# A change to a kernel

A Trainium2 kernel in raw Bass. Each change is traced through the code before it is run; then its result is given, and at the end why.

## The inputs

From the reference program:

~~~python
kernel_name = 'mk_perceiver_d2_seqx_r8_b15bf7'
~~~

The reference program's inputs, by name, type and shape:

~~~text
x: float32 [1, 64, 128]
ctx_1024: float32 [1, 6272, 128]
L0_xattn_Wq: float32 [128, 128]
L0_xattn_bq: float32 [128]
L0_xattn_Wk: float32 [128, 128]
L0_xattn_bk: float32 [128]
L0_xattn_Wv: float32 [128, 128]
L0_xattn_bv: float32 [128]
L0_xattn_Wo: float32 [128, 128]
L0_xattn_bo: float32 [128]
L0_attn_Wq: float32 [16, 64, 128]
L0_attn_bq: float32 [16, 64]
L0_attn_Wk: float32 [16, 64, 128]
L0_attn_bk: float32 [16, 64]
L0_attn_Wv: float32 [16, 64, 128]
L0_attn_bv: float32 [16, 64]
L0_attn_proj: float32 [1024, 128]
L0_ffn_router_w: float32 [128, 8]
L0_ffn_w1: float32 [8, 128, 128]
L0_ffn_w2: float32 [8, 128, 128]
L0_ffn_shared_gate_up: float32 [128, 256]
L0_ffn_shared_down: float32 [128, 128]
L0_ffn_shared_gate_w: float32 [128, 1]
L1_xattn_Wq: float32 [128, 128]
L1_xattn_bq: float32 [128]
L1_xattn_Wk: float32 [128, 128]
L1_xattn_bk: float32 [128]
L1_xattn_Wv: float32 [128, 128]
L1_xattn_bv: float32 [128]
L1_xattn_Wp: float32 [128, 128]
L1_xattn_bp: float32 [128]
L1_xattn_q_gamma: float32 [8]
L1_xattn_q_beta: float32 [8]
L1_xattn_k_gamma: float32 [8]
L1_xattn_k_beta: float32 [8]
L1_attn_qkv_w: float32 [384, 128]
L1_attn_qkv_b: float32 [384]
L1_attn_proj_w: float32 [128, 128]
L1_attn_proj_b: float32 [128]
L1_ffn_gate_w: float32 [128, 32]
L1_ffn_shared_gate_w: float32 [128, 256]
L1_ffn_shared_up_w: float32 [128, 256]
L1_ffn_shared_down_w: float32 [256, 128]
L1_ffn_routed_gate_w: float32 [32, 128, 256]
L1_ffn_routed_up_w: float32 [32, 128, 256]
L1_ffn_routed_down_w: float32 [32, 256, 128]
~~~

## The kernel

This version passes the check below. Parts that the changes do not touch are left out, as marked.

~~~python
from contextlib import ExitStack
import numpy as np
import concourse.bass as bass
from concourse import mybir
F32 = mybir.dt.float32
F32R = mybir.dt.float32r
U32 = mybir.dt.uint32
ALU = mybir.AluOpType
ACT = mybir.ActivationFunctionType
AX = mybir.AxisListType.X
P = 128
T = 64
D = 128
S = 6272
H = 16
DH = D // H
# ... lines 17 to 21 left out
BT = 4
NB = -(-NT // BT)
CW = BT * P
AUG = DH + 1
SH = 16
SD = 64
NP_ = SH // 2
E0, E1 = 8, 32
F0, F1 = 128, 256
EW = 3 * F1
# ... lines 32 to 36 left out
CTX_PIECES = [0, 512, 1536, 3072, 4608, S]
MAXN = 2 * NB
# ... lines 39 to 44 stand in the diff
    l, g = divmod(G, NG)
    return l * (NB + (NG - 1) * MAXN) + (NB + (g - 1) * MAXN if g else 0)
def width(c):
    return min(CW, S - c * CW)
def tiles(i):
# ... lines 50 to 55 stand in the diff
        ("w1", P, (E0 + 2) * F0), ("w2", P, E0 * D), ("sdown0", P, D), ("router0", P, E0 + 1)]
CONST = [("ident", P, P), ("avg", P, P), ("sel", P, 2 * AUG), ("fold", P, T), ("hmask", QROWS, HG),
         ("headmask", P, H), ("causal", P, T), ("iota", P, E1), ("cos", T, DH), ("sin", T, DH),
         ("qgb", QROWS, 2), ("kgb", P, 2), ("x", T, D)]
ROWS = [("bv0", T, D), ("bo0", T, D), ("bv1", T, D), ("bp1", T, D), ("bproj1", T, D), ("bqkv1", T, 3 * D)]
SMALL1 = [("wv1", P, D), ("wp1", P, D), ("wproj1", P, D), ("gate1", P, E1)]
RAW1 = [("wk1", P, D), ("wq1", P, D), ("cen", P, P), ("cen3", P, NG * QROWS), ("bk1", P, 1), ("bq1x3", QROWS, NG)]
TAIL1 = [("wqkv1", P, 3 * D), ("sgu1", P, 2 * F1), ("sdown1", P, 2 * D)]
# ... lines 64 to 67 left out
assert (E1 - NEAR) * EW <= words("early") + words("late")
def perceiver(nc, ctxT, packs, experts, out):
    with ExitStack() as ctx:
        def sb(name, shape, dt=F32):
            return ctx.enter_context(nc.sbuf_tensor(name, shape, dt))
        def sem(name):
            return ctx.enter_context(nc.semaphore(name))
        ps = ctx.enter_context(nc.psum_tensor("ps", [P, 8, 512], F32))
        arena = sb("arena", [P, 3 * S])
        ctx_sb, khi, klo = arena[:, 0:S], arena[:, S:2 * S], arena[:, 2 * S:3 * S]
        kst = sb("kst", [P, 2, S], F32R)
        qst = sb("qst", [P, NG, GQ], F32R)
        vaug = sb("vaug", [P, NT, H, AUG])
        prob = sb("prob", [P, 2, BT * GQ])
        w0 = sb("w0", [P, words("early") + words("late")])
        consts = sb("consts", [P, words("const")])
        rows = sb("rows", [T, words("rows")])
        small1 = sb("small1", [P, words("small1")])
# ... lines 86 to 91 stand in the diff
        yT2 = sb("yT2", [P, 2 * T])
        attT = sb("attT", [P, T])
        avsb = sb("avsb", [P, GQ])
        eps_col = sb("eps_col", [P, 1])
        mx = sb("mx", [P, 2, NB])
        mneg = sb("mneg", [P, 2])
        mhl = sb("mhl", [P, 2, 2])
        st6 = sb("st6", [T, 6])
        mv = sb("mv", [T, 2])
        lnv = sb("lnv", [T, 1])
        rstd = sb("rstd", [T, 1])
        stat = sb("stat", [P, 4 * 16])
        idx8 = sb("idx8", [P, 8], U32)
        view = {}
# ... lines 106 to 113 left out
        ident = view["ident"]
        yT = yT2[:, 0:T]
        x = view["x"]
        flat = prob.rearrange("p a b -> p (a b)")
        q_a, q_b = scratch[:, 0:256], scratch[:, 256:512]
        sa_q, sa_k, sa_s = flat[:, 0:1024], flat[:, 1024:1536], flat[:, 1536:2048]
        sa_pT, sa_v = flat[:, 0:1024], scratch[:, 0:1024]
        s1_qkv, s1_r = scratch[0:T, 0:3 * D], scratch[0:T, 3 * D:7 * D]
        SL = (E0 + 2) // 2
        f0_sig, f0_h, f0_hT = (flat[:, k * SL * F0:(k + 1) * SL * F0] for k in range(3))
# ... lines 124 to 132 stand in the diff
        in_ctx = [sem(f"in_ctx{i}") for i in range(len(CTX_PIECES) - 1)]
        in_stack = [[sem(f"in_stack{s}{k}") for k in range(len(KC))] for s in range(2)]
        in_exp = [sem(f"in_exp{i}") for i in range(3)]
        zeroed = sem("zeroed")
        v_ones = sem("v_ones")
        ones_set = sem("ones_set")
        k_proj = sem("k_proj")
        k_full = sem("k_full")
        k_split = sem("k_split")
        k_sq = sem("k_sq")
# ... lines 143 to 149 stand in the diff
        max_made = sem("max_made")
        max_read = sem("max_read")
        shift_cols = sem("shift_cols")
        shift_rows = sem("shift_rows")
        shift_ready = sem("shift_ready")
        scores_done = sem("scores_done")
        exp_done = sem("exp_done")
        av_done = sem("av_done")
        acc_copied = sem("acc_copied")
# ... lines 159 to 166 stand in the diff
            return once[name]
        block = ctx.enter_context(nc.Block())
        @block.sync
        def _(sp):
# ... lines 171 to 174 left out
            def stack(l, g, k):
                G = NG * l + g
                b0, b1 = KC[k]
                a, b = b0 * CW, min(b1 * CW, S)
                sp.wait_ge(k_split, l * NB + min(b1, NB))
                if G >= 2:
                    sp.wait_ge(scores_done, NB * (G - 2) + b1)
                for r, src in ((0, khi), (1, khi), (2, klo)):
# ... lines 183 to 210 left out
            load_experts(1, NEAR, E1)
# ... lines 212 to 222 left out
            sp.wait_ge(ev("out_ready"), 1)
            sp.dma_start(out, x).then_inc(out_stored, 16)
            sp.wait_ge(out_stored, 16)
        @block.gpsimd
        def _(pool):
            nc.gpsimd.memset(vaug[:, :, :, DH], 1.0).then_inc(v_ones, 1)
            pool.wait_ge(v_ones, 1)
# ... lines 230 to 248 stand in the diff
            def link(ins):
                n[0] += 1
                ins.then_inc(act_step, 1)
                act.wait_ge(act_step, n[0])
            nc.scalar.preload_act_table_set("natural_log_exp_and_others")
# ... lines 254 to 259 left out
            def keys0(c):
                a, b = c * CW, c * CW + width(c)
                act.wait_ge(k_proj, c + 1)
# ... lines 263 to 274 stand in the diff
                        v = (c - 1) % 2
                        a, b = (c - 1) * CW, (c - 1) * CW + width(c - 1)
                        act.wait_ge(k_var, c)
                        link(nc.scalar.activation(khi[:, a:b], ps[:, 2 + v, 0:b - a], ACT.Ln, bias=eps_col[:, 0:1]))
                        nc.scalar.activation(khi[:, a:b], khi[:, a:b], ACT.Exp, scale=-0.5).then_inc(k_rstd, 1)
                    key_step[0] = c + 1
            def exps(l):
                for g in range(NG):
                    for i in range(NB):
# ... lines 284 to 288 left out
                        b0 = 2 * (B % 2)
                        nc.scalar.activation(prob[:, B % 2, 0:w],
# ... lines 291 to 299 stand in the diff
            for c in range(-KEYS_AHEAD, NB):
                if c + KEYS_AHEAD < NB:
# ... lines 302 to 304 left out
            exps(0)
            act.wait_ge(ev("l1_weights"), 1)
# ... lines 307 to 322 stand in the diff
            nc.scalar.activation(stat[:, 10:11], ps[:, 6, E0:E0 + 1], ACT.Tanh, scale=0.5).then_inc(ev("ffn0_exp"), 1)
            act.wait_ge(ev("ffn0_hidden"), 1)
# ... lines 325 to 333 stand in the diff
            for c in range(NB):
                v_out(1, c)
            exps(1)
            norm_std("ln4")
# ... lines 338 to 347 stand in the diff
            def link(ins):
                n[0] += 1
                ins.then_inc(dve_step, 1)
                dve.wait_ge(dve_step, n[0])
# ... lines 352 to 364 stand in the diff
                qv = q_b[0:QROWS, :].rearrange("p (g q) -> p g q", g=NG)
                for h in range(HG):
                    last = V.tensor_scalar(qst[0:QROWS, :, h * T:(h + 1) * T], qv, view["hmask"][:, h:h + 1], None, ALU.mult)
                last.then_inc(q_ready, 1)
            def max_chunk(G, m):
                k, p = m // 2, m % 2
                dve.wait_ge(max_made, max_count(G) + m + 1)
                V.reduce_max(mx[:, p, k:k + 1], ps[:, 4 + m % 2, 0:width(k)], AX).then_inc(max_read, 1)
            def max_pair(G, k):
                dve.wait_ge(max_made, max_count(G) + k + 1)
                b0 = 4 + 2 * (k % 2)
                V.tensor_reduce(mx[:, :, k], ps[:, b0:b0 + 2, 0:width(k)], AX, ALU.max).then_inc(max_read, 1)
            def shift(G):
                dve.wait_ge(max_read, max_count(G + 1))
                link(V.tensor_reduce(mneg[:, :], mx[:, :, :], AX, ALU.max))
                link(V.tensor_scalar(mneg[:, :], mneg[:, :], -1.0, None, ALU.mult))
                link(V.tensor_copy(mhl[:, :, 0].bitcast(F32R), mneg[:, :]))
                V.tensor_tensor(mhl[:, :, 1].bitcast(F32R), mneg[:, :], mhl[:, :, 0], ALU.subtract).then_inc(shift_cols, 1)
# ... lines 383 to 385 left out
            def copy_acc(G):
                dve.wait_ge(av_done, NB * (G + 1))
                if G >= 1:
# ... lines 389 to 402 stand in the diff
                dve.wait_ge(k_full, c + 1)
                V.scalar_tensor_tensor(klo[:, a:b], ps[:, c % 2, 0:width(c)], view["bk0"], khi[:, a:b],
                                       ALU.add, ALU.subtract).then_inc(k_split, 1)
            def cross(l):
                G0 = NG * l
                for k in range(NB):
                    if l == 0 and k + KEYS_AHEAD < NB:
                        split(k + KEYS_AHEAD)
# ... lines 411 to 415 left out
                for g in range(NG):
                    for i in range(NB):
# ... lines 418 to 427 left out
                        if G == 0 and i == 1:
# ... lines 429 to 434 stand in the diff
                            V.tensor_copy(wq1c[:, :], ps[:, 7, 0:NG * QROWS]).then_inc(ev("l1_weights"), 1)
                copy_acc(G0 + NG - 1)
            def cross_out(l, bv, bo, tag):
                dve.wait_ge(o_ready, NG * (l + 1))
                o = ps[0:T, 7, 0:H * AUG].rearrange("p (h a) -> p h a", a=AUG)
                link(V.reciprocal(stat[0:T, 0:H], o[:, :, DH]))
                att = y[:, :].rearrange("p (h a) -> p h a", a=DH)
                link(V.tensor_tensor(att, o[:, :, 0:DH], stat[0:T, 0:H].unsqueeze(2).to_broadcast([T, H, DH]), ALU.mult))
                V.tensor_tensor(y[:, :], y[:, :], bv, ALU.add).then_inc(ev(f"{tag}_att"), 1)
                link(V.tensor_tensor(x, x, bo, ALU.add))
                dve.wait_ge(ev(f"{tag}_attps"), 1)
                V.tensor_copy(attT[:, :], ps[:, 6, 0:T]).then_inc(ev(f"{tag}_attT"), 1)
                dve.wait_ge(ev(f"{tag}_proj"), 1)
                link(V.tensor_tensor(x, ps[0:T, 6, 128:256], x, ALU.add))
            def softmax(tag, bnk):
                s3 = sa_s[:].rearrange("p (j k) -> p j k", k=T)
                mask = view["causal"].unsqueeze(1).to_broadcast([P, 8, T])
                dve.wait_ge(ev(f"{tag}_scores"), 1)
                link(V.tensor_tensor(s3, ps[:, bnk, :].rearrange("p (j k) -> p j k", k=T), mask, ALU.add))
                link(V.tensor_reduce(stat[:, 0:8], s3, AX, ALU.max))
                V.tensor_tensor(s3, s3, stat[:, 0:8].unsqueeze(2).to_broadcast([P, 8, T]),
                                ALU.subtract).then_inc(ev(f"{tag}_shifted"), 1)
                dve.wait_ge(ev(f"{tag}_exp"), 1)
                link(V.tensor_reduce(stat[:, 8:16], s3, AX, ALU.add))
                link(V.reciprocal(stat[:, 8:16], stat[:, 8:16]))
                V.tensor_tensor(s3, s3, stat[:, 8:16].unsqueeze(2).to_broadcast([P, 8, T]),
                                ALU.mult).then_inc(ev(f"{tag}_probs"), 1)
# ... lines 462 to 469 left out
            split(0)
            split(1)
            dve.wait_ge(ev("q0_ps"), 1)
            link(V.tensor_tensor(q_a[0:QROWS, :].rearrange("p (g q) -> p g q", g=NG),
                                 ps[0:QROWS, 6, 256:256 + NG * T].rearrange("p (g q) -> p g q", g=NG),
                                 view["bq0x3"].unsqueeze(2).to_broadcast([QROWS, NG, T]), ALU.add))
            stack_queries()
            for c in range(2, KEYS_AHEAD):
                split(c)
# ... lines 479 to 481 left out
            norm("ln1")
# ... lines 483 to 485 left out
            for hh in range(2):
                r = slice(64 * hh, 64 * hh + 64)
                V.tensor_tensor(q3[r, :, r], ps[r, 4, :].rearrange("p (j q) -> p j q", q=T),
# ... lines 489 to 497 stand in the diff
            dve.wait_ge(ev("sa0_proj"), 1)
            link(V.scalar_tensor_tensor(x, ps[0:T, 7, 0:D], SD ** -0.5, x, ALU.mult, ALU.add))
            norm("ln2", 2)
            dve.wait_ge(ev("ffn0_logits"), 1)
            lg = stat[:, 16:16 + E0]
            link(V.tensor_copy(lg, ps[:, 6, 0:E0]))
            link(V.max(stat[:, 24:32], lg))
            V.tensor_scalar(stat[:, 8:9], stat[:, 24:25], -1.0, None, ALU.mult).then_inc(ev("ffn0_negmax"), 1)
            link(V.max_index(idx8[:, :], stat[:, 24:32], lg))
            link(V.tensor_copy(stat[:, 32:34], idx8[:, 0:2]))
            link(V.tensor_scalar(stat[:, 40:48], view["iota"][:, 0:E0], stat[:, 32:33], None, ALU.is_equal))
            link(V.scalar_tensor_tensor(stat[:, 40:48], view["iota"][:, 0:E0], stat[:, 33:34], stat[:, 40:48],
                                        ALU.is_equal, ALU.add))
            dve.wait_ge(ev("ffn0_exp"), 1)
            link(V.reciprocal(stat[:, 9:10], stat[:, 9:10]))
            wt = stat[:, 56:56 + SL]
            V.scalar_tensor_tensor(wt[0:T, :], stat[0:T, 0:SL], stat[0:T, 9:10], stat[0:T, 40:40 + SL],
                                   ALU.mult, ALU.mult)
            V.scalar_tensor_tensor(wt[T:P, 0:E0 - SL], stat[T:P, SL:E0], stat[T:P, 9:10], stat[T:P, 40 + SL:48],
                                   ALU.mult, ALU.mult)
            V.tensor_scalar(wt[T:P, SL - 2:SL - 1], stat[T:P, 10:11], 0.5, 0.5, ALU.mult, ALU.add)
            dve.wait_ge(ev("ffn0_sig"), 1)
            link(V.tensor_scalar(f0_sig[:], f0_sig[:], 0.5, 0.5, ALU.mult, ALU.add))
            hid = ps[:, 4:6, :].rearrange("p a b -> p (a b)")
            link(V.tensor_tensor(f0_h[:], hid[:, 0:SL * F0], f0_sig[:], ALU.mult))
            up = slice((SL - 1) * F0, SL * F0)
            shared = slice((SL - 2) * F0, (SL - 1) * F0)
            link(V.tensor_tensor(f0_h[T:P, shared], hid[T:P, up], f0_h[T:P, shared], ALU.mult))
            h3 = f0_h[:].rearrange("p (s f) -> p s f", f=F0)
# ... lines 527 to 541 stand in the diff
                                 bq1c[0:QROWS, :].unsqueeze(2).to_broadcast([QROWS, NG, T]), ALU.add))
            V.tensor_tensor(q_b[0:QROWS, :], q_a[0:QROWS, :], q_a[0:QROWS, :], ALU.mult).then_inc(ev("q1_sq"), 1)
            dve.wait_ge(ev("q1_std"), 1)
            link(V.tensor_tensor(q_a[0:QROWS, :], q_a[0:QROWS, :], q_b[0:QROWS, :], ALU.mult))
# ... lines 546 to 552 stand in the diff
            dve.wait_ge(ev("sa1_qkv"), 1)
            link(V.tensor_tensor(s1_qkv, ps[0:T, 4, 0:3 * D], view["bqkv1"], ALU.add))
            qk = s1_qkv[:, 0:2 * D].rearrange("p (h a) -> p h a", a=DH)
# ... lines 556 to 558 left out
            V.tensor_tensor(r1, qk, view["cos"].unsqueeze(1).to_broadcast([T, 2 * H, DH]), ALU.mult)
            V.tensor_tensor(r2[:, :, 0:half], qk[:, :, half:DH],
                            view["sin"][:, 0:half].unsqueeze(1).to_broadcast([T, 2 * H, half]), ALU.mult)
            link(V.tensor_tensor(r2[:, :, half:DH], qk[:, :, 0:half],
                                 view["sin"][:, half:DH].unsqueeze(1).to_broadcast([T, 2 * H, half]), ALU.mult))
            V.tensor_tensor(s1_r[:, 0:2 * D], s1_r[:, 0:2 * D], s1_r[:, 2 * D:4 * D], ALU.add).then_inc(ev("sa1_rope"), 1)
            link(V.tensor_tensor(x, x, view["bproj1"], ALU.add))
            dve.wait_ge(ev("sa1_qkT"), 1)
            V.tensor_copy(attT[:, :], ps[:, 7, 0:T])
            V.tensor_tensor(sa_q[:].rearrange("p (h k) -> p h k", k=T),
                            ps[:, 7, T:2 * T].unsqueeze(1).to_broadcast([P, H, T]),
                            view["headmask"].unsqueeze(2).to_broadcast([P, H, T]), ALU.mult).then_inc(ev("sa1_qk"), 1)
# ... lines 571 to 574 left out
            V.tensor_copy(attT[:, :], ps[:, 6, 0:T]).then_inc(ev("sa1_oTs"), 1)
            dve.wait_ge(ev("sa1_proj"), 1)
            link(V.tensor_tensor(x, ps[0:T, 6, 128:256], x, ALU.add))
            norm("ln5")
            dve.wait_ge(ev("ffn1_logits"), 1)
            lg = stat[0:T, 16:16 + E1]
            link(V.tensor_copy(lg, ps[0:T, 6, 0:E1]))
# ... lines 582 to 640 stand in the diff
                    for i in range(len(in_ctx)):
                        if CTX_PIECES[i] <= a < CTX_PIECES[i + 1]:
                            pe.wait_ge(in_ctx[i], 16)
                if c >= 2:
                    pe.wait_ge(k_split if l == 0 else k_sq, c - 1)
                one(ps[:, c % 2, 0:width(c)], w, ctx_sb[:, a:b]).then_inc(k_proj, 1)
            def var_chunk(c):
                a, b = c * CW, c * CW + width(c)
                pe.wait_ge(k_sq, c + 1)
                if c >= 2:
                    pe.wait_ge(k_rstd, c - 1)
                one(ps[:, 2 + c % 2, 0:width(c)], view["avg"], khi[:, a:b]).then_inc(k_var, 1)
            def v_chunk(l, c, w):
                if c >= 2:
                    pe.wait_ge(v_set, l * NB + c - 1)
                for t in range(tiles(c)):
                    for hh in range(2):
                        a = (BT * c + t) * P + 64 * hh
                        last = one(ps[64 * hh:64 * hh + 64, 2 + c % 2, t * D:(t + 1) * D], ctx_sb[:, a:a + 64], w)
                last.then_inc(v_proj, 1)
            def stack_there(G, k):
                for j, (b0, b1) in enumerate(KC):
                    if b0 == k:
                        pe.wait_ge(in_stack[G % 2][j], 48 * (G // 2 + 1))
            def max_scores(G, k, p, bnk):
                a, b = k * CW, k * CW + width(k)
                return one(ps[:, bnk, 0:width(k)], qst[:, G % NG, p * P:(p + 1) * P], kst[:, G % 2, a:b])
# ... lines 668 to 681 left out
            def shift(G):
                pe.wait_ge(shift_cols, G + 1)
                for p in range(2):
                    last = one(ps[QROWS:KROWS, 7, 256 + p * P:256 + (p + 1) * P], mhl[:, p, :], ident)
                last.then_inc(shift_rows, 1)
            def scores(G, i):
# ... lines 688 to 697 left out
            def weighted(G, i):
# ... lines 699 to 703 left out
                for t in range(tiles(i)):
                    for p in range(2):
                        h = HG * g + 2 * p
                        last = one(ps[32 * t:32 * t + 2 * AUG, 6, p * P:(p + 1) * P],
# ... lines 708 to 711 left out
            def gather(G):
                g = G % NG
                pe.wait_ge(acc_copied, G + 1)
                for h in range(HG):
                    c = (HG * g + h) * AUG
                    last = one(ps[0:T, 7, c:c + AUG], avsb[:, h * T:(h + 1) * T],
                               view["sel"][:, (h % 2) * AUG:(h % 2 + 1) * AUG])
                last.then_inc(o_ready, 1)
            def cross(l):
# ... lines 721 to 724 left out
                for g in range(NG):
                    G = G0 + g
                    for i in range(NB):
                        n = LEAD + 2 * (g * NB + i)
                        scores(G, i)
# ... lines 730 to 741 left out
                        if G == 0 and i == 0:
                            pe.wait_ge(in_pack["raw1"], 16)
                            one(ps[:, 7, 0:D], view["wk1"], view["cen"])
                            one(ps[:, 7, D:D + 1], view["cen"], view["bk1"])
                            one(ps[0:QROWS, 7, D + 1:D + 1 + NG], view["cen"][0:QROWS, 0:QROWS],
                                view["bq1x3"]).then_inc(ev("l1_wkps"), 1)
                        if G == 0 and i == 3:
                            pe.wait_ge(ev("l1_wk"), 1)
                            one(ps[:, 7, 0:NG * QROWS], view["wq1"], view["cen3"]).then_inc(ev("l1_wqps"), 1)
                weighted(G0 + NG - 1, NB - 1)
                gather(G0 + NG - 1)
            def cross_out(w, tag):
                pe.wait_ge(ev(f"{tag}_att"), 1)
                nc.tensor.transpose(ps[:, 6, 0:T], y[:, :], ident[0:T, 0:T]).then_inc(ev(f"{tag}_attps"), 1)
                pe.wait_ge(ev(f"{tag}_attT"), 1)
                one(ps[0:T, 6, 128:256], attT[:, :], w).then_inc(ev(f"{tag}_proj"), 1)
            def turn_probs(tag, steps=0):
                pe.wait_ge(ev(f"{tag}_probs"), 1)
                pt = ps[0:T, 4:6, :].rearrange("p a b -> p (a b)")
# ... lines 761 to 767 stand in the diff
            pe.wait_ge(in_pack["early"], 16)
# ... lines 769 to 771 left out
            for g in range(NG):
                last = one(ps[0:QROWS, 6, 256 + g * T:256 + (g + 1) * T], view["wq0x3"][:, g * QROWS:(g + 1) * QROWS], yT[:, :])
# ... lines 774 to 785 left out
            pe.wait_ge(v_set, NB)
# ... lines 787 to 802 stand in the diff
            last.then_inc(ev("sa0_scores"), 1)
# ... lines 804 to 845 stand in the diff
            pe.wait_ge(ev("q1_sq"), 1)
            one(ps[0:QROWS, 6, 256:256 + NG * T], view["avg"][0:QROWS, 0:QROWS], q_b[0:QROWS, :]).then_inc(ev("q1_var"), 1)
            pe.wait_ge(k_rstd, NB)
# ... lines 849 to 859 left out
            yT_of("ln4")
            pe.wait_ge(in_pack["tail1"], 16)
            one(ps[0:T, 4, 0:3 * D], yT[:, :], view["wqkv1"]).then_inc(ev("sa1_qkv"), 1)
            pe.wait_ge(ev("sa1_rope"), 1)
            for k in range(2):
                last = nc.tensor.transpose(ps[:, 7, k * T:(k + 1) * T], s1_r[:, k * D:(k + 1) * D], ident[0:T, 0:T])
            last.then_inc(ev("sa1_qkT"), 1)
            pe.wait_ge(ev("sa1_qk"), 1)
            for hh in range(2):
                last = one(ps[64 * hh:64 * hh + 64, 6, :], attT[:, :], sa_q[:, hh * 512:(hh + 1) * 512])
            last.then_inc(ev("sa1_scores"), 1)
            turn_probs("sa1")
            for h in range(H):
                hh, j = h // 8, h % 8
                last = one(ps[0:T, 7, h * DH:(h + 1) * DH], sa_pT[0:T, j * P + hh * T:j * P + hh * T + T],
# ... lines 875 to 877 left out
            nc.tensor.transpose(ps[:, 6, 0:T], y[:, :], ident[0:T, 0:T]).then_inc(ev("sa1_oT"), 1)
            pe.wait_ge(ev("sa1_oTs"), 1)
# ... lines 880 to 917 stand in the diff
    same = (head[:, None] == head[None, :]).astype(np.float32) / DH
    cen = np.eye(P, dtype=np.float32) - same
    c["ident"] = np.eye(P, dtype=np.float32)
# ... lines 921 to 925 left out
    c["fold"] = (np.arange(P)[:, None] % T == np.arange(T)[None, :]).astype(np.float32)
# ... lines 927 to 930 left out
    c["iota"] = np.tile(np.arange(E1, dtype=np.float32), (P, 1))
# ... lines 932 to 940 left out
def _layout(i):
# ... lines 942 to 948 left out
    for n, m in (("wqa", "Wq"), ("wka", "Wk"), ("wva", "Wv")):
        a[n] = i["L0_attn_" + m].reshape(SH * SD, D).T
# ... lines 951 to 967 left out
    a["kgb"] = np.stack([np.tile(i["L1_xattn_k_gamma"], H), np.tile(i["L1_xattn_k_beta"], H)], axis=1)
# ... lines 969 to 997 left out
~~~

## The check

Each version is built for the chip and then run in the instruction-level simulator with its race detector on. The run must end, and the outputs must be finite and agree with the reference within bounds. A version can fail by a data race, a semaphore race, a deadlock, NaN or inf, wrong values, a read of memory that it has not written, or a refusal by the build. The simulator fills memory that was never written with NaN and refuses most reads of bytes that still belong to an earlier tile. The race detector takes semaphore waits and drains, with what follows from them, as order. Queue order serves between TensorE's matmuls and transposes, except in the row-tile case below; on another engine it does not order a compute instruction's write after an earlier compute instruction's read, whatever the distance. It also counts as data races, when nothing orders them, two engines on one PSUM bank and 32-partition quadrant, reads included; two matmuls from different row tiles of one tiling mode into one bank and quadrant; and two Pool instructions in which different Q7 cores both read or both write the same 16 partitions, the cores being counted from each operand's start partition. A wait on an engine's compute instruction covers its earlier compute instructions. Most reads of SBUF or PSUM bytes last written under another tensor's name are refused, padding included.

## Change 1, to the kernel above

~~~diff
--- before.py
+++ after.py
@@ -39,6 +39,10 @@
 LEAD = 4
 KEYS_AHEAD = 6
 SHIFT_AT = NB - LEAD // 2
+STEPS = NB + 1
+DONE = {"out": 2, "ln1": 3, "qk": 5, "v": 7, "probs": 7, "z": 8, "ln2": 9, "ffn": 12, "h": 13, "ln3": STEPS}
+ACT_DONE = {"ln1": 2, "v": 5, "exp": 5, "ln2": 8, "ffn": 9, "ln3": 13}
+HI_DONE = {"scores": 3, "z": 6, "h": 10, "y": 11}
 def v_schedule(c):
     return range(min(NB, max(0, c - 2) + max(0, c - 11)), min(NB, max(0, c - 1) + max(0, c - 10)))
 def max_count(G):
@@ -50,6 +54,7 @@
     return min(BT, NT - i * BT)
 def max_stream(G0, a, b):
     return [(G0 + 1 + n // MAXN, n % MAXN) for n in range(a, min(b, (NG - 1) * MAXN))]
+HE_CHUNKS = [(0, 2), (2, 8), (8, 16), (16, 24), (24, E1)]
 EARLY = [("wk0", P, D), ("wv0", P, D), ("bk0", P, 1), ("wq0x3", P, NG * QROWS), ("bq0x3", QROWS, NG), ("wo0", P, D)]
 LATE = [("wqa", P, SH * SD), ("wka", P, SH * SD), ("wva", P, SH * SD), ("proja", P, NP_ * D),
         ("bqa", P, NP_), ("bka", P, NP_), ("bva", P, SH),
@@ -86,6 +91,7 @@
         wk1c = sb("wk1c", [P, D])
         wq1c = sb("wq1c", [P, NG * QROWS])
         bk1c = sb("bk1c", [P, 1])
+        bk1g = sb("bk1g", [P, 1])
         bq1c = sb("bq1c", [P, NG])
         scratch = sb("scratch", [P, 1024])
         y = sb("y", [T, D])
@@ -124,9 +130,8 @@
         vflat = vaug.rearrange("p t h a -> p (t h a)")
         f1_mask, f1_x, f1_h1 = (vflat[:, k * E1 * T:(k + 1) * E1 * T].rearrange("p (e q) -> p e q", e=E1) for k in range(3))
         f1_he = (f1_x, f1_h1)
-        f1_gu, f1_sig, f1_h, f1_hT = flat[:, 0:512], flat[:, 512:768], flat[:, 768:1024], flat[:, 1024:1280]
-        y2 = flat[:, 1280:1408]
-        f1_bc = flat[0:T, 1408:1664].rearrange("p (k c) -> p k c", k=2)
+        f1_u, f1_sig, f1_h = (flat[0:T, k * 2 * F1:(k + 1) * 2 * F1].rearrange("p (w f) -> p w f", w=2) for k in range(3))
+        f1_hT, y2, f1_row = flat[:, 1536:1792], flat[:, 1792:1920], flat[:, 1920:1984]
         def expert(e):
             return arena[:, e * EW:(e + 1) * EW] if e < NEAR else w0[:, (e - NEAR) * EW:(e - NEAR + 1) * EW]
         in_pack = {n: sem("in_" + n) for n in PACKS}
@@ -143,7 +148,6 @@
         k_var = sem("k_var")
         k_rstd = sem("k_rstd")
         k_scaled = sem("k_scaled")
-        k_aff = sem("k_aff")
         v_proj = sem("v_proj")
         v_set = sem("v_set")
         q_ready = sem("q_ready")
@@ -159,8 +163,15 @@
         o_ready = sem("o_ready")
         dve_step = sem("dve_step")
         act_step = sem("act_step")
-        out_stored = sem("out_stored")
+        out_stored = sem("out_stored"); dbgsem = sem("dbgsem"); dbg = nc.dram_tensor("dbg",(6,T,D),F32,kind="ExternalOutput").ap()
+        ln_var = sem("ln_var")
+        ln_std = sem("ln_std")
+        ln_y = sem("ln_y")
+        ln_ps = sem("ln_ps")
+        ln_yT = sem("ln_yT")
         once = {}
+        def nth(tag):
+            return int(tag[2:]) + 1
         def ev(name):
             if name not in once:
                 once[name] = sem(name)
@@ -230,19 +241,12 @@
             for s in range(2):
                 nc.gpsimd.memset(kst[QROWS:P, s, :].bitcast(F32), 1.0).then_inc(ones_set, 1)
                 pool.wait_ge(ones_set, s + 1)
-            def split(c):
-                a, b = c * CW, c * CW + width(c)
-                pool.wait_ge(k_full, NB + c + 1)
-                nc.gpsimd.tensor_tensor(klo[:, a:b], klo[:, a:b], khi[:, a:b], ALU.subtract).then_inc(k_split, 1)
             pool.wait_ge(av_done, NG * NB)
             nc.gpsimd.memset(flat[:, 0:1024], 0.0).then_inc(ev("qbd_zero"), 1)
-            for c in range(NB + 1):
-                if c < NB:
-                    a, b = c * CW, c * CW + width(c)
-                    pool.wait_ge(k_rstd, c + 1)
-                    nc.gpsimd.tensor_tensor(klo[:, a:b], klo[:, a:b], khi[:, a:b], ALU.mult).then_inc(k_scaled, 1)
-                if c >= 1:
-                    split(c - 1)
+            for c in range(NB):
+                a, b = c * CW, c * CW + width(c)
+                pool.wait_ge(k_rstd, c + 1)
+                nc.gpsimd.tensor_tensor(klo[:, a:b], klo[:, a:b], khi[:, a:b], ALU.mult).then_inc(k_scaled, 1)
         @block.scalar
         def _(act):
             n = [0]
@@ -263,12 +267,13 @@
                 nc.scalar.activation(khi[:, a:b].bitcast(F32R), ps[:, c % 2, 0:width(c)], ACT.Identity,
                                      bias=view["bk0"]).then_inc(k_full, 1)
             key_step = [0]
-            def key_steps(n):
-                for c in range(key_step[0], min(key_step[0] + n, NB + 1)):
+            def keys_until(n):
+                for c in range(key_step[0], n):
                     if c < NB:
                         a, b = c * CW, c * CW + width(c)
                         act.wait_ge(k_proj, NB + c + 1)
-                        nc.scalar.activation(klo[:, a:b], ps[:, c % 2, 0:width(c)], ACT.Identity, bias=bk1c[:, 0:1])
+                        nc.scalar.activation(klo[:, a:b], ps[:, c % 2, 0:width(c)], ACT.Identity, bias=bk1g[:, 0:1],
+                                             scale=view["kgb"][:, 0:1])
                         nc.scalar.activation(khi[:, a:b], ps[:, c % 2, 0:width(c)], ACT.Square,
                                              bias=bk1c[:, 0:1]).then_inc(k_sq, 1)
                     if c >= 1:
@@ -291,9 +296,11 @@
                                              ps[:, b0:b0 + 2, :].rearrange("p a b -> p (a b)")[:, 0:w],
                                              ACT.Exp, scale=XSCALE).then_inc(exp_done, 1)
             def norm_std(tag):
-                act.wait_ge(ev(f"{tag}_var"), 1)
+                act.wait_ge(ln_var, nth(tag))
+                act.dma_start(dbg[int(tag[2:])], x).then_inc(dbgsem, 16)
+                act.wait_ge(dbgsem, 16*(int(tag[2:])+1))
                 link(nc.scalar.activation(lnv[:, 0:1], mv[:, 1:2], ACT.Ln, bias=eps_col[0:T, 0:1]))
-                nc.scalar.activation(rstd[:, 0:1], lnv[:, 0:1], ACT.Exp, scale=-0.5).then_inc(ev(f"{tag}_std"), 1)
+                nc.scalar.activation(rstd[:, 0:1], lnv[:, 0:1], ACT.Exp, scale=-0.5).then_inc(ln_std, 1)
             act.wait_ge(ev("eps_set"), 1)
             norm_std("ln0")
             act.wait_ge(in_pack["early"], 16)
@@ -307,16 +314,18 @@
             for s in range(2):
                 for k in range(len(KC)):
                     act.wait_ge(in_stack[s][k], 48 * 2)
-            key_steps(1)
+            keys_until(ACT_DONE["ln1"])
             norm_std("ln1")
-            key_steps(3)
+            keys_until(ACT_DONE["v"])
+            act.wait_ge(ev("sa0_shifted"), 1)
+            nc.scalar.activation(sa_s[:], sa_s[:], ACT.Exp, scale=SD ** -0.5).then_inc(ev("sa0_exp"), 1)
+            keys_until(ACT_DONE["exp"])
             act.wait_ge(ev("sa0_v"), 1)
             nc.scalar.activation(sa_v[0:T, :], ps[0:T, 4:6, :].rearrange("p a b -> p (a b)"),
                                  ACT.Copy).then_inc(ev("sa0_vs"), 1)
-            act.wait_ge(ev("sa0_shifted"), 1)
-            nc.scalar.activation(sa_s[:], sa_s[:], ACT.Exp, scale=SD ** -0.5).then_inc(ev("sa0_exp"), 1)
-            key_steps(4)
+            keys_until(ACT_DONE["ln2"])
             norm_std("ln2")
+            keys_until(ACT_DONE["ffn"])
             nc.scalar.preload_act_table_set("exp_and_others")
             act.wait_ge(ev("ffn0_negmax"), 1)
             nc.scalar.activation(stat[:, 0:E0], ps[:, 6, 0:E0], ACT.Exp, bias=stat[:, 8:9], accum_out=stat[:, 9:10])
@@ -325,9 +334,9 @@
             nc.scalar.activation(f0_sig[:], ps[:, 4:6, :].rearrange("p a b -> p (a b)")[:, 0:SL * F0],
                                  ACT.Tanh, scale=0.5).then_inc(ev("ffn0_sig"), 1)
             nc.scalar.preload_act_table_set("natural_log_exp_and_others")
-            key_steps(4)
+            keys_until(ACT_DONE["ln3"])
             norm_std("ln3")
-            key_steps(NB + 1)
+            keys_until(STEPS)
             act.wait_ge(ev("q1_var"), 1)
             link(nc.scalar.activation(q_b[0:QROWS, :], ps[0:QROWS, 6, 256:256 + NG * T], ACT.Ln, bias=eps_col[0:QROWS, 0:1]))
             nc.scalar.activation(q_b[0:QROWS, :], q_b[0:QROWS, :], ACT.Exp, scale=-0.5).then_inc(ev("q1_std"), 1)
@@ -338,10 +347,14 @@
             act.wait_ge(ev("sa1_shifted"), 1)
             nc.scalar.activation(sa_s[:], sa_s[:], ACT.Exp, scale=DH ** -0.5).then_inc(ev("sa1_exp"), 1)
             norm_std("ln5")
+            nc.scalar.preload_act_table_set("exp_and_others")
             act.wait_ge(ev("top1"), 1)
-            nc.scalar.activation(stat[0:T, 8:9], stat[0:T, 0:1], ACT.Exp, scale=-1.0).then_inc(ev("top1_exp"), 1)
-            act.wait_ge(ev("gu_folded"), 1)
-            nc.scalar.activation(f1_sig, ps[:, 5, 0:F1], ACT.Exp, scale=-1.0).then_inc(ev("ffn1_sig"), 1)
+            nc.scalar.activation(stat[0:T, 8:9], stat[0:T, 0:1], ACT.Tanh, scale=0.5).then_inc(ev("top1_tanh"), 1)
+            act.wait_ge(ev("ffn1_shared"), 1)
+            nc.scalar.activation(f1_sig[:, 1, :], ps[0:T, 5, 0:F1], ACT.Tanh, scale=0.5).then_inc(ev("shared_tanh"), 1)
+            act.wait_ge(ev("top1_score"), 1)
+            act.wait_ge(ev("ffn1_gu"), 1)
+            nc.scalar.activation(f1_sig[:, 0, :], ps[0:T, 4, 0:F1], ACT.Tanh, scale=stat[0:T, 11:12]).then_inc(ev("ffn1_sig"), 1)
         @block.vector
         def _(dve):
             n = [0]
@@ -352,13 +365,13 @@
             V = nc.vector
             def norm(tag, copies=1):
                 link(V.bn_stats(st6[:, :], x))
-                V.bn_aggr(mv[:, :], st6[:, :]).then_inc(ev(f"{tag}_var"), 1)
-                dve.wait_ge(ev(f"{tag}_var"), 1)
-                dve.wait_ge(ev(f"{tag}_std"), 1)
-                V.tensor_scalar(y[:, :], x, mv[:, 0:1], rstd[:, 0:1], ALU.subtract, ALU.mult).then_inc(ev(f"{tag}_y"), 1)
-                dve.wait_ge(ev(f"{tag}_ps"), 1)
+                V.bn_aggr(mv[:, :], st6[:, :]).then_inc(ln_var, 1)
+                dve.wait_ge(ln_var, nth(tag))
+                dve.wait_ge(ln_std, nth(tag))
+                V.tensor_scalar(y[:, :], x, mv[:, 0:1], rstd[:, 0:1], ALU.subtract, ALU.mult).then_inc(ln_y, 1)
+                dve.wait_ge(ln_ps, nth(tag))
                 V.tensor_copy(yT2[:, 0:copies * T].rearrange("p (c t) -> p c t", t=T),
-                              ps[:, 7, 0:T].unsqueeze(1).to_broadcast([P, copies, T])).then_inc(ev(f"{tag}_yT"), 1)
+                              ps[:, 7, 0:T].unsqueeze(1).to_broadcast([P, copies, T])).then_inc(ln_yT, 1)
             def stack_queries():
                 link(V.tensor_copy(q_b[0:QROWS, :].bitcast(F32R), q_a[0:QROWS, :]))
                 link(V.tensor_tensor(q_b[GC:2 * GC, :].bitcast(F32R), q_a[GC:2 * GC, :], q_b[GC:2 * GC, :], ALU.subtract))
@@ -389,14 +402,15 @@
                     dve.wait_ge(o_ready, G)
                 V.tensor_copy(avsb[:, :], ps[:, 6, 0:GQ]).then_inc(acc_copied, 1)
             key_step = [0]
-            def key_steps(n):
-                for c in range(key_step[0], min(key_step[0] + n, NB)):
+            def keys_until(n):
+                for c in range(key_step[0], min(n, NB)):
                     a, b = c * CW, c * CW + width(c)
                     dve.wait_ge(k_scaled, c + 1)
-                    V.tensor_scalar(klo[:, a:b], klo[:, a:b], view["kgb"][:, 0:1], view["kgb"][:, 1:2],
-                                    ALU.mult, ALU.add).then_inc(k_aff, 1)
-                    dve.wait_ge(k_aff, c + 1)
-                    V.tensor_copy(khi[:, a:b].bitcast(F32R), klo[:, a:b]).then_inc(k_full, 1)
+                    V.tensor_scalar(khi[:, a:b].bitcast(F32R), klo[:, a:b], view["kgb"][:, 1:2], None,
+                                    ALU.add).then_inc(k_full, 1)
+                    dve.wait_ge(k_full, NB + c + 1)
+                    V.scalar_tensor_tensor(klo[:, a:b], klo[:, a:b], view["kgb"][:, 1:2], khi[:, a:b],
+                                           ALU.add, ALU.subtract).then_inc(k_split, 1)
                     key_step[0] = c + 1
             def split(c):
                 a, b = c * CW, c * CW + width(c)
@@ -429,6 +443,7 @@
                             dve.wait_ge(ev("l1_wkps"), 1)
                             V.tensor_copy(wk1c[:, :], ps[:, 7, 0:D])
                             V.tensor_copy(bk1c[:, :], ps[:, 7, D:D + 1])
+                            V.tensor_tensor(bk1g[:, :], ps[:, 7, D:D + 1], view["kgb"][:, 0:1], ALU.mult)
                             V.tensor_copy(bq1c[0:QROWS, :], ps[0:QROWS, 7, D + 1:D + 1 + NG]).then_inc(ev("l1_wk"), 1)
                         if G == 0 and i == 4:
                             dve.wait_ge(ev("l1_wqps"), 1)
@@ -489,9 +504,9 @@
                                 view["bqa"][r].unsqueeze(2).to_broadcast([64, NP_, T]), ALU.add)
             V.tensor_tensor(sa_k[:].rearrange("p (j q) -> p j q", q=T), ps[:, 5, :].rearrange("p (j q) -> p j q", q=T),
                             view["bka"].unsqueeze(2).to_broadcast([P, NP_, T]), ALU.add).then_inc(ev("sa0_qk"), 1)
-            key_steps(2)
+            keys_until(HI_DONE["scores"])
             softmax("sa0", 6)
-            key_steps(3)
+            keys_until(HI_DONE["z"])
             dve.wait_ge(ev("sa0_z"), 1)
             V.tensor_tensor(sa_k[:].rearrange("p (h q) -> p h q", h=SH), ps[:, 6, :].rearrange("p (h q) -> p h q", h=SH),
                             view["bva"].unsqueeze(2).to_broadcast([P, SH, T // 2]), ALU.add).then_inc(ev("sa0_zT"), 1)
@@ -527,15 +542,16 @@
             V.tensor_tensor(h3[0:T, SL - 1, :], h3[0:T, SL - 1, :], wt[0:T, SL - 1:SL].to_broadcast([T, F0]), ALU.mult)
             V.tensor_tensor(h3[:, 0:SL - 1, :], h3[:, 0:SL - 1, :], wt[:, 0:SL - 1].unsqueeze(2).to_broadcast([P, SL - 1, F0]),
                             ALU.mult).then_inc(ev("ffn0_h"), 1)
-            key_steps(2)
+            keys_until(HI_DONE["h"])
             dve.wait_ge(ev("ffn0_hT"), 1)
             V.tensor_copy(f0_hT[:, (SL - 1) * F0:(SL - 1) * F0 + T], ps[:, 6, 64:64 + T])
             V.tensor_copy(f0_hT[:, 0:(SL - 1) * F0], ps[:, 7, :]).then_inc(ev("ffn0_hTs"), 1)
-            key_steps(2)
+            keys_until(HI_DONE["y"])
             dve.wait_ge(ev("ffn0_y"), 1)
             link(V.tensor_tensor(x, ps[0:T, 4, 0:D], x, ALU.add))
             norm("ln3")
             V.memset(qst[QROWS:P, :, :].bitcast(F32), 0.0)
+            keys_until(NB)
             dve.wait_ge(ev("q1_ps"), 1)
             qa3 = q_a[0:QROWS, :].rearrange("p (g q) -> p g q", g=NG)
             link(V.tensor_tensor(qa3, ps[0:QROWS, 6, 0:NG * T].rearrange("p (g q) -> p g q", g=NG),
@@ -546,7 +562,6 @@
             link(V.tensor_scalar(q_a[0:QROWS, :], q_a[0:QROWS, :], view["qgb"][:, 0:1], view["qgb"][:, 1:2],
                                  ALU.mult, ALU.add))
             stack_queries()
-            key_steps(NB)
             cross(1)
             cross_out(1, view["bv1"], view["bp1"], "x1")
             norm("ln4")
@@ -582,59 +597,63 @@
             V.max(stat[0:T, 0:8], lg).then_inc(ev("top1"), 1)
             dve.wait_ge(ev("top1"), 1)
             link(V.max_index(idx8[0:T, :], stat[0:T, 0:8], lg))
-            link(V.tensor_copy(stat[0:T, 9:10], idx8[0:T, 0:1]))
-            dve.wait_ge(ev("top1_exp"), 1)
-            link(V.tensor_scalar(stat[0:T, 10:11], stat[0:T, 8:9], 1.0, None, ALU.add))
-            link(V.reciprocal(stat[0:T, 10:11], stat[0:T, 10:11]))
-            link(V.memset(f1_bc[:, :, :], 0.0))
-            V.tensor_scalar(f1_bc[:, 0, :], f1_bc[:, 0, :], stat[0:T, 9:10], None, ALU.add)
-            V.tensor_scalar(f1_bc[:, 1, :], f1_bc[:, 1, :], stat[0:T, 10:11], None, ALU.add).then_inc(ev("ffn1_bc"), 1)
-            dve.wait_ge(ev("ffn1_bcps"), 1)
-            link(V.tensor_tensor(attT[:, :], ps[:, 7, T:2 * T], yT[:, :], ALU.mult))
+            V.tensor_copy(stat[0:T, 9:10], idx8[0:T, 0:1]).then_inc(ev("top1_index"), 1)
+            dve.wait_ge(ev("index_row"), 1)
+            link(V.tensor_copy(f1_row, ps[:, 7, 0:T]))
+            for e in range(E1):
+                V.scalar_tensor_tensor(f1_x[:, e, :], f1_row, view["iota"][:, e:e + 1], yT[:, :],
+                                       ALU.is_equal, ALU.mult).then_inc(ev("ffn1_x"), 1)
+            dve.wait_ge(ev("top1_tanh"), 1)
+            link(V.tensor_scalar(stat[0:T, 10:11], stat[0:T, 8:9], 0.5, 0.5, ALU.mult, ALU.add))
+            V.tensor_scalar(stat[0:T, 11:12], stat[0:T, 10:11], 0.5, None, ALU.mult).then_inc(ev("top1_score"), 1)
+            link(V.tensor_tensor(stat[0:T, 12:13], stat[0:T, 10:11], stat[0:T, 10:11], ALU.mult))
+            dve.wait_ge(ev("shared_tanh"), 1)
+            V.tensor_copy(f1_u[:, 1, :], ps[T:P, 5, 0:F1])
+            link(V.tensor_scalar(f1_sig[:, 1, :], f1_sig[:, 1, :], 0.5, 0.5, ALU.mult, ALU.add))
+            link(V.tensor_tensor(f1_h[:, 1, :], ps[0:T, 5, 0:F1], f1_sig[:, 1, :], ALU.mult))
+            V.tensor_tensor(f1_h[:, 1, :], f1_h[:, 1, :], f1_u[:, 1, :], ALU.mult).then_inc(ev("shared_h"), 1)
             EC = 8
             for c in range(E1 // EC):
                 es = slice(c * EC, (c + 1) * EC)
-                link(V.tensor_tensor(f1_mask[:, es, :], ps[:, 7, 0:T].unsqueeze(1).to_broadcast([P, EC, T]),
-                                     view["iota"][:, es].unsqueeze(2).to_broadcast([P, EC, T]), ALU.is_equal))
-                V.tensor_tensor(f1_x[:, es, :], f1_mask[:, es, :], attT[:, :].unsqueeze(1).to_broadcast([P, EC, T]),
-                                ALU.mult).then_inc(ev("ffn1_x"), 1)
+                V.tensor_tensor(f1_mask[:, es, :], f1_row.unsqueeze(1).to_broadcast([P, EC, T]),
+                                view["iota"][:, es].unsqueeze(2).to_broadcast([P, EC, T]), ALU.is_equal)
             dve.wait_ge(ev("ffn1_gu"), 1)
-            V.tensor_copy(f1_gu, ps[:, 4, :]).then_inc(ev("ffn1_gus"), 1)
+            V.tensor_copy(f1_u[:, 0, :], ps[T:P, 4, 0:F1])
             dve.wait_ge(ev("ffn1_sig"), 1)
-            link(V.tensor_scalar(f1_sig, f1_sig, 1.0, None, ALU.add))
-            link(V.reciprocal(f1_sig, f1_sig))
-            link(V.tensor_tensor(f1_sig, ps[:, 5, 0:F1], f1_sig, ALU.mult))
-            V.tensor_tensor(f1_h, ps[:, 5, F1:2 * F1], f1_sig, ALU.mult).then_inc(ev("ffn1_h"), 1)
+            link(V.tensor_scalar(f1_sig[:, 0, :], f1_sig[:, 0, :], 0.5, 0.5, ALU.mult, ALU.add))
+            link(V.scalar_tensor_tensor(f1_h[:, 0, :], ps[0:T, 4, 0:F1], stat[0:T, 12:13], f1_sig[:, 0, :],
+                                        ALU.mult, ALU.mult))
+            V.tensor_tensor(f1_h[:, 0, :], f1_h[:, 0, :], f1_u[:, 0, :], ALU.mult).then_inc(ev("ffn1_h"), 1)
+            dve.wait_ge(ev("shared_hT"), 1)
+            V.tensor_copy(f1_hT[:, P:2 * P], ps[:, 6, P:2 * P]).then_inc(ev("shared_hTs"), 1)
             dve.wait_ge(ev("ffn1_hT"), 1)
-            link(V.tensor_copy(f1_hT, ps[:, 6, 0:2 * P]))
-            for c in range(E1 // EC):
-                es = slice(c * EC, (c + 1) * EC)
+            link(V.tensor_copy(f1_hT[:, 0:P], ps[:, 6, 0:P]))
+            for a, b in HE_CHUNKS:
                 for k in range(2):
-                    last = V.tensor_tensor(f1_he[k][:, es, :], f1_mask[:, es, :],
-                                           f1_hT[:, k * P + T:(k + 1) * P].unsqueeze(1).to_broadcast([P, EC, T]), ALU.mult)
+                    last = V.tensor_tensor(f1_he[k][:, a:b, :], f1_mask[:, a:b, :],
+                                           f1_hT[:, k * T:(k + 1) * T].unsqueeze(1).to_broadcast([P, b - a, T]), ALU.mult)
                 last.then_inc(ev("ffn1_he"), 1)
             dve.wait_ge(ev("ffn1_d"), 1)
-            V.tensor_copy(y2, ps[:, 4, 0:D]).then_inc(ev("ffn1_ds"), 1)
+            V.tensor_copy(y2, ps[:, 5, 0:D]).then_inc(ev("ffn1_ds"), 1)
             dve.wait_ge(ev("ffn1_out"), 1)
-            V.tensor_tensor(x, ps[0:T, 5, 0:D], x, ALU.add).then_inc(ev("out_ready"), 1)
+            V.tensor_tensor(x, ps[0:T, 4, 0:D], x, ALU.add).then_inc(ev("out_ready"), 1)
         @block.tensor
         def _(pe):
             mm = nc.tensor.matmul
             def one(out_, lhsT, rhs, start=True, stop=True):
                 return mm(out_, lhsT, rhs, start=start, stop=stop, skip_group_check=True)
             key_step = [0]
-            def key_steps(n):
-                for c in range(key_step[0], min(key_step[0] + n, NB + 1)):
+            def keys_until(n):
+                for c in range(key_step[0], n):
                     if c < NB:
                         key_chunk(1, c, wk1c[:, :])
                     if c >= 1:
                         var_chunk(c - 1)
                     key_step[0] = c + 1
-            def yT_of(tag, steps=0):
-                key_steps(steps)
-                pe.wait_ge(ev(f"{tag}_y"), 1)
-                nc.tensor.transpose(ps[:, 7, 0:T], y[:, :], ident[0:T, 0:T]).then_inc(ev(f"{tag}_ps"), 1)
-                pe.wait_ge(ev(f"{tag}_yT"), 1)
+            def yT_of(tag):
+                pe.wait_ge(ln_y, nth(tag))
+                nc.tensor.transpose(ps[:, 7, 0:T], y[:, :], ident[0:T, 0:T]).then_inc(ln_ps, 1)
+                pe.wait_ge(ln_yT, nth(tag))
             def key_chunk(l, c, w):
                 a, b = c * CW, c * CW + width(c)
                 if l == 0:
@@ -761,7 +780,7 @@
                 for j in range(8):
                     last = nc.tensor.transpose(pt[:, j * P:(j + 1) * P], sa_s[:, j * T:(j + 1) * T], ident)
                 last.then_inc(ev(f"{tag}_pT"), 1)
-                key_steps(steps)
+                keys_until(steps)
                 pe.wait_ge(ev(f"{tag}_pTs"), 1)
             pe.wait_ge(in_pack["const"], 16)
             yT_of("ln0")
@@ -787,16 +806,17 @@
             pe.wait_ge(v_ones, 1)
             pe.wait_ge(ones_set, 2)
             cross(0)
-            key_steps(2)
+            keys_until(DONE["out"])
             cross_out(view["wo0"], "x0")
-            yT_of("ln1", 1)
+            keys_until(DONE["ln1"])
+            yT_of("ln1")
             pe.wait_ge(in_pack["late"], 16)
             for w, bnk in (("wqa", 4), ("wka", 5)):
                 for h in range(SH):
                     last = one(ps[64 * (h % 2):64 * (h % 2) + 64, bnk, (h // 2) * T:(h // 2 + 1) * T],
                                view[w][:, h * SD:(h + 1) * SD], yT[:, :])
             last.then_inc(ev("sa0_q"), 1)
-            key_steps(1)
+            keys_until(DONE["qk"])
             pe.wait_ge(ev("sa0_qk"), 1)
             for j in range(NP_):
                 last = one(ps[:, 6, j * T:(j + 1) * T], sa_q[:, j * P:(j + 1) * P], sa_k[:, j * T:(j + 1) * T])
@@ -804,42 +824,45 @@
             for k in range(2):
                 last = one(ps[0:T, 4 + k, :], yT[:, :], view["wva"][:, k * 512:(k + 1) * 512])
             last.then_inc(ev("sa0_v"), 1)
-            key_steps(2)
+            keys_until(DONE["v"])
+            turn_probs("sa0", DONE["probs"])
             pe.wait_ge(ev("sa0_vs"), 1)
-            turn_probs("sa0", 1)
             for h in range(SH):
                 for u in range(2):
                     q0 = (h // 2) * P + (h % 2) * T
                     last = one(ps[64 * u:64 * u + 64, 6, h * (T // 2):(h + 1) * (T // 2)],
                                sa_v[0:T, h * SD:(h + 1) * SD], sa_pT[0:T, q0 + u:q0 + T:2])
             last.then_inc(ev("sa0_z"), 1)
-            key_steps(1)
+            keys_until(DONE["z"])
             pe.wait_ge(ev("sa0_zT"), 1)
             zT = sa_k[:].rearrange("p (s r) -> p r s", r=NP_)
             for r in range(NP_):
                 last = one(ps[0:T, 7, 0:D], zT[:, r, :], view["proja"][:, r * D:(r + 1) * D],
                            start=(r == 0), stop=(r == NP_ - 1))
             last.then_inc(ev("sa0_proj"), 1)
-            yT_of("ln2", 1)
+            keys_until(DONE["ln2"])
+            yT_of("ln2")
             one(ps[:, 6, 0:E0 + 1], yT2[:, :], view["router0"]).then_inc(ev("ffn0_logits"), 1)
             hid = ps[:, 4:6, :].rearrange("p a b -> p (a b)")
             for a, b in ((0, 512), (512, SL * F0)):
                 for hh in range(2):
                     last = one(hid[64 * hh:64 * hh + 64, a:b], yT[:, :], view["w1"][:, hh * SL * F0 + a:hh * SL * F0 + b])
             last.then_inc(ev("ffn0_hidden"), 1)
-            key_steps(3)
+            keys_until(DONE["ffn"])
             pe.wait_ge(ev("ffn0_h"), 1)
             nc.tensor.transpose(ps[:, 6, 64:64 + T], f0_h[0:T, (SL - 1) * F0:SL * F0], ident[0:T, 0:T])
             for k in range(SL - 1):
                 last = nc.tensor.transpose(ps[:, 7, k * P:(k + 1) * P], f0_h[:, k * F0:(k + 1) * F0], ident)
             last.then_inc(ev("ffn0_hT"), 1)
+            keys_until(DONE["h"])
             pe.wait_ge(ev("ffn0_hTs"), 1)
             for e in range(E0 + 1):
                 hh, k = e // SL, e % SL
                 last = one(ps[0:T, 4, 0:D], f0_hT[:, k * P + hh * T:k * P + hh * T + T],
                            view["w2"][:, e * D:(e + 1) * D] if e < E0 else view["sdown0"], start=(e == 0), stop=(e == E0))
             last.then_inc(ev("ffn0_y"), 1)
-            yT_of("ln3", 3)
+            keys_until(STEPS)
+            yT_of("ln3")
             for g in range(NG):
                 last = one(ps[0:QROWS, 6, g * T:(g + 1) * T], wq1c[:, g * QROWS:(g + 1) * QROWS], yT[:, :])
             last.then_inc(ev("q1_ps"), 1)
@@ -880,38 +903,41 @@
             one(ps[0:T, 6, 128:256], attT[:, :], view["wproj1"]).then_inc(ev("sa1_proj"), 1)
             yT_of("ln5")
             one(ps[0:T, 6, 0:E1], yT[:, :], view["gate1"]).then_inc(ev("ffn1_logits"), 1)
-            one(ps[0:T, 5, :], yT[:, :], view["sgu1"])
-            pe.wait_ge(ev("ffn1_bc"), 1)
-            for k in range(2):
-                last = one(ps[:, 7, k * T:(k + 1) * T], f1_bc[:, k, :], ident[0:T, 0:T])
-            last.then_inc(ev("ffn1_bcps"), 1)
+            for hh in range(2):
+                last = one(ps[64 * hh:64 * hh + 64, 5, 0:F1], yT[:, :], view["sgu1"][:, hh * F1:(hh + 1) * F1])
+            last.then_inc(ev("ffn1_shared"), 1)
+            pe.wait_ge(ev("top1_index"), 1)
+            one(ps[:, 7, 0:T], stat[0:T, 9:10].to_broadcast([T, P]), ident[0:T, 0:T]).then_inc(ev("index_row"), 1)
             for s in in_exp:
                 pe.wait_ge(s, 16)
             for e in range(E1):
-                if e % 8 == 0:
-                    pe.wait_ge(ev("ffn1_x"), e // 8 + 1)
-                o = 64 * (e % 2)
-                last = one(ps[o:o + 64, 4, :], f1_x[:, e, :], expert(e)[:, 0:2 * F1], start=(e < 2), stop=(e >= E1 - 2))
+                pe.wait_ge(ev("ffn1_x"), e + 1)
+                for hh in range(2):
+                    last = one(ps[64 * hh:64 * hh + 64, 4, 0:F1], f1_x[:, e, :], expert(e)[:, hh * F1:(hh + 1) * F1],
+                               start=(e == 0), stop=(e == E1 - 1))
             last.then_inc(ev("ffn1_gu"), 1)
-            pe.wait_ge(ev("ffn1_gus"), 1)
-            one(ps[64:128, 5, :], view["fold"], f1_gu).then_inc(ev("gu_folded"), 1)
+            pe.wait_ge(ev("shared_h"), 1)
+            for k in range(2):
+                last = nc.tensor.transpose(ps[:, 6, P + k * T:P + (k + 1) * T], f1_h[:, 1, k * P:(k + 1) * P], ident[0:T, 0:T])
+            last.then_inc(ev("shared_hT"), 1)
             pe.wait_ge(ev("ffn1_h"), 1)
             for k in range(2):
-                last = nc.tensor.transpose(ps[:, 6, k * P:(k + 1) * P], f1_h[:, k * P:(k + 1) * P], ident)
+                last = nc.tensor.transpose(ps[:, 6, k * T:(k + 1) * T], f1_h[:, 0, k * P:(k + 1) * P], ident[0:T, 0:T])
             last.then_inc(ev("ffn1_hT"), 1)
-            pe.wait_ge(ev("ffn1_he"), 1)
+            pe.wait_ge(ev("shared_hTs"), 1)
             for k in range(2):
-                one(ps[64 * k:64 * k + 64, 4, 0:D], f1_hT[:, k * P:k * P + T], view["sdown1"][:, k * D:(k + 1) * D],
+                one(ps[64 * k:64 * k + 64, 5, 0:D], f1_hT[:, P + k * T:P + (k + 1) * T], view["sdown1"][:, k * D:(k + 1) * D],
                     start=True, stop=False)
             for e in range(E1):
-                if e % 8 == 0:
-                    pe.wait_ge(ev("ffn1_he"), e // 8 + 1)
+                for c, (a, b) in enumerate(HE_CHUNKS):
+                    if a == e:
+                        pe.wait_ge(ev("ffn1_he"), c + 1)
                 for k in range(2):
-                    last = one(ps[64 * k:64 * k + 64, 4, 0:D], f1_he[k][:, e, :],
+                    last = one(ps[64 * k:64 * k + 64, 5, 0:D], f1_he[k][:, e, :],
                                expert(e)[:, 2 * F1 + k * D:2 * F1 + (k + 1) * D], start=False, stop=(e == E1 - 1))
             last.then_inc(ev("ffn1_d"), 1)
             pe.wait_ge(ev("ffn1_ds"), 1)
-            one(ps[0:T, 5, 0:D], view["fold"], y2).then_inc(ev("ffn1_out"), 1)
+            one(ps[0:T, 4, 0:D], view["fold"], y2).then_inc(ev("ffn1_out"), 1)
 def _constants():
     c = {}
     head = np.arange(P) // DH
~~~

### Trace

1. The diff, hunk by hunk.
 - Constants: STEPS, DONE, ACT_DONE, HI_DONE, HE_CHUNKS. New tile bk1g [P,1].
 - f1 views are re-cut over `flat`: u 0:512, sig 512:1024, h 1024:1536, hT 1536:1792, y2 1792:1920, row 1920:1984.
 - k_aff goes. Shared ln_* counters replace the per-tag events. A DRAM output `dbg` and a semaphore dbgsem are added.
 - Pool loses its layer-1 split.
 - ACT applies gamma to the keys, DVE applies beta and makes khi and klo. All three key loops become keys_until.
 - ACT runs the sa0 exponential before the sa0_v copy; PE moves its sa0_vs wait behind turn_probs.
 - Layer-1 FFN: tanh sigmoids, index row in bank 7, gate and up on partition halves of banks 4 and 5, both hidden transposes in bank 6, down projection in bank 5, fold in bank 4.

2. Does the dbg store race with x? ACT waits `ln_var, nth(tag)`, which covers DVE's earlier writes of x, then waits `dbgsem, 16*(int(tag[2:])+1)` before the instruction that increments ln_std. DVE next writes x only after `dve.wait_ge(ln_std, nth(tag))`. Each transfer adds the full 16 before the next begins. dbg[0] to dbg[5] are disjoint. Closed by the ln_std wait.

3. Can a shared counter be met early? nth gives 1 to 6 for ln0 to ln5. Each of ln_var, ln_std, ln_y, ln_ps, ln_yT has one incrementing engine, and each norm round passes through all of them before the next. No.

4. Key arithmetic and buffers. Old: gamma*((k+b)*rstd)+beta. New: klo = gamma*k + bk1g with bk1g = b*gamma, times rstd on Pool, plus beta in khi, and the residual `klo + beta - khi`. The same values result. bk1g is written before the l1_weights increment, and ACT waits `l1_weights`. DVE waits k_scaled c+1 before overwriting khi, and k_full NB+c+1 before the residual. For c=0 that is 14, after 13 increments by ACT in layer 0. k_split then continues from 13 on DVE.

5. Do the key loops deadlock (NB=13, STEPS=14)? PE step c needs k_sq c, from ACT step c-1; ACT step c needs k_proj 13+c+1 and k_var c, from PE step c.
 - First: PE reaches 2 before cross_out, so ACT steps 0 and 1 run before ln1. PE step 2 needs k_sq 2, present.
 - Middle: PE steps 5 and 6 follow sa0_v. Step 6 runs var_chunk(5), needing k_sq 6 from ACT step 5, which stands after the sa0_v copy; sa0_v is already incremented and sa0_shifted has been supplied, so ACT gets there. DVE's HI_DONE 3 needs k_rstd 3, from ACT step 3, before ACT waits sa0_shifted.
 - FFN: PE step 10 needs k_sq 10, from ACT step 9, after ffn0_sig; ffn0_hidden precedes it. DVE at 10 needs ACT step 10, fed by PE's DONE 12.
 - Last: PE step 13 needs k_sq 13, from ACT step 12, inside ACT_DONE 13; ACT step 13 then needs k_var 13. No cycle.

6. Does turn_probs("sa0") overwrite v in banks 4 and 5 before ACT copies it, now that `pe.wait_ge(ev("sa0_vs"), 1)` comes afterwards? sa0_probs does not cover the copy, since the exponential is earlier on ACT. But keys_until(7) precedes turn_probs, and its var_chunk(5) waits k_sq 6. ACT's sixth Square is issued after the v copy, and a wait on an engine's compute instruction covers its earlier compute instructions. That wait closes it.

7. Index and expert inputs. `stat[0:T, 9:10].to_broadcast([T, P])` against the identity puts index[q] on every partition of bank 7, after top1_index. DVE copies it to f1_row with a link, then writes 32 f1_x slices; PE waits ffn1_x e+1. At e=0 start is set on each half; at e=31 stop. The halves occupy quadrants 0-1 and 2-3, so neither clears the other's written bits.

8. FFN values. Formerly the input was scaled by score s, giving s²·g·u·sigmoid(s·g). Now ACT takes tanh with scale 0.5*s, DVE makes 0.5*tanh+0.5, then multiplies g by s² (stat 12:13), the sigmoid and u. Equal. The up halves are copied from partitions 64:128 to 0:64, so later two-SBUF-input operations start alike.

9. Banks 5 and 4. In bank 5 ACT reads rows 0:64 and DVE waits shared_tanh before reading; PE's rewrite comes after shared_h. In bank 4 ACT reads rows 0:64 while DVE copies rows 64:128: different quadrants, which the Trainium skill's PSUM page says may be accessed together. DVE reads rows 0:64 only after ffn1_sig. Ordered.

10. Bank 6 in order. PE: shared transposes into `ps[:, 6, P + k*T:...]`, columns 128:256, increment shared_hT; `pe.wait_ge(ev("ffn1_h"), 1)`; transposes into `ps[:, 6, k*T:(k+1)*T]`, columns 0:128, increment ffn1_hT; only then `pe.wait_ge(ev("shared_hTs"), 1)`.
 DVE: the last multiply increments ffn1_h; then `dve.wait_ge(ev("shared_hT"), 1)`; then `V.tensor_copy(f1_hT[:, P:2 * P], ps[:, 6, P:2 * P])` increments shared_hTs; then the wait on ffn1_hT.
 Does anything order DVE's read of columns 128:256 against PE's writes of columns 0:128? The read is issued after the instruction that raised ffn1_h, so PE's ffn1_h wait does not cover it. In the other direction DVE waits only shared_hT, which precedes the second pair of transposes. PE waits shared_hTs after those transposes, too late.
 The columns are disjoint, but both accesses span all 128 partitions of bank 6. The PSUM page says collisions go by bank and quadrant rather than address, TensorE write against VectorE read included. The suspicion stands: once ffn1_h is raised, both engines go to bank 6 together.

11. The tail: HE_CHUNKS counts 1 to 5 match the waits at e = 0, 2, 8, 16, 24. Down sums in bank 5 start once per half from sdown1, then accumulate; ffn1_ds orders the fold in bank 4. No further fault.

12. Weighing. Steps 2 to 9 and 11 close on named waits. Step 10 has two engines on bank 6, all quadrants, with no wait in either direction, on every schedule. The forecast is a PSUM bank conflict reported as a data race between the shared_hT copy on DVE and the routed hidden transposes on PE.

Verdict before the run: it fails with a data race (chance of passing: 6 in 100).

### Result

The version failed with a data race.

~~~text
PsumBankConflict: PSUM bank conflict (core 0): PE WRITE(ps) and the earlier DVE READ(ps) both use PSUM bank 6, partitions 0-31, and nothing orders them: the earlier instruction is DVE instruction #433 and engine PE is only synchronized with DVE instructions through #432.
Prior Instruction I-1690 : DVE TensorCopy wait:S[shared_hT]>=1 out=[dt.float32@prob_set+1664:[[2048, 128], [1, 128]]] in=[dt.float32@ps_set+3200:[[4096, 128], [1, 128]]]  update:S[shared_hTs]++1
Current Instruction I-4228 :  PE Matmult wait:S[ffn1_h]>=1 out=[dt.float32@ps_set+3072:[[4096, 128], [1, 64]]] in=[dt.float32@consts_set:[[602, 64], [1, 64]], dt.float32@prob_set+1024:[[2048, 64], [1, 128]]] start_tensor_calc=True stop_tensor_calc=True is_transpose=True tile_size=(64, 128) tile_position=(0, 0) 
Prior Instruction Traceback:
  File 
~~~

## Trying a fix

Step 10 found this fault. The message's bank 6 pair is DVE instruction #433, the shared_hT copy out of columns 128:256, and PE's I-4228, a routed transpose waiting only on ffn1_h, which reaches #432. PE must wait on shared_hTs before that transpose, not after the pair.

~~~diff
--- before.py
+++ after.py
@@ -922,8 +922,8 @@
             last.then_inc(ev("shared_hT"), 1)
             pe.wait_ge(ev("ffn1_h"), 1)
+            pe.wait_ge(ev("shared_hTs"), 1)
             for k in range(2):
                 last = nc.tensor.transpose(ps[:, 6, k * T:(k + 1) * T], f1_h[:, 0, k * P:(k + 1) * P], ident[0:T, 0:T])
             last.then_inc(ev("ffn1_hT"), 1)
-            pe.wait_ge(ev("shared_hTs"), 1)
             for k in range(2):
                 one(ps[64 * k:64 * k + 64, 5, 0:D], f1_hT[:, P + k * T:P + (k + 1) * T], view["sdown1"][:, k * D:(k + 1) * D],
~~~

The wait on shared_hTs puts the DVE read of bank 6 before the routed transposes, and it still precedes the down projection. No cycle arises: the copy needs only shared_hT, which PE raises earlier, and DVE waits on ffn1_hT only after raising shared_hTs. Counts and space are unchanged. The printed accesses to banks 4 and 5 after this point have their waits, so the remaining risk is a fault in the tail or in values that the race hid. Chance of passing: 90 in 100.

The patched version passed the check.

The run confirms the order by wait: the version passes, though not run on a chip. The patch cures the fault by making PE's routed transposes wait for DVE's shared copy, and gives up their overlap. The rest of change 1 stays, dbg store included. Another place to mend is DVE: issuing the shared_hT wait and copy before the multiply that raises ffn1_h would let PE's existing wait cover the read. That variant was not run.

## Why change 1 failed

The deciding rule, two engines on one bank and 32-partition quadrant whatever the columns, is in the check and on the Trainium skill's PSUM page.

Before the change one pair of transposes filled columns 0:256 of bank 6, and a single DVE copy waited for both. No second PE write came after that read.

A chip is open to harm: the page has a TensorE write against a VectorE read raising `PSUM_COLLISION` and returning wrong data when they overlap. This kernel on a chip: not run.

The trace in hindsight. The forecast of failure was right, and step 10 decided it.

Step 5 holds on a recount. `k_scaled` 10 needs `k_rstd` 10, from ACT step 10, and that step needs `k_var` 10, from PE step 10, which lies inside `DONE["ffn"]` = 12. ACT step 9 does come after `ffn0_sig`: `ACT_DONE["ffn"]` = 9 covers steps up to 8, and `ACT_DONE["ln3"]` runs step 9.

The pass of the patched version settles, for the checker, the doubts of steps 2 to 9 and 11, the dbg store of step 2 included.

To carry over. When two PE results share a 32-partition quadrant of one PSUM bank, in different columns or not, check that a wait orders the other engine's copy of the first against PE's write of the second: either PE waits for the copy, or, if the columns are disjoint, the copy waits for both writes. An increment issued ahead of that copy does not cover it.
